# A change to a kernel

A Trainium2 kernel in raw Bass. Each change is traced through the code before it is run; then its result is given, and at the end why.

## The inputs

From the reference program:

~~~python
kernel_name = 'mk_decoder_preln_d2_seqx_r4_00a3cb'
~~~

The reference program's inputs, by name, type and shape:

~~~text
x: float32 [4, 512, 256]
ctx_1024: float32 [4, 1024, 256]
L0_attn_Wq: float32 [256, 256]
L0_attn_bq: float32 [256]
L0_attn_Wk: float32 [256, 256]
L0_attn_bk: float32 [256]
L0_attn_Wv: float32 [256, 256]
L0_attn_bv: float32 [256]
L0_xattn_gamma_media: float32 [256]
L0_xattn_beta_media: float32 [256]
L0_xattn_gamma_lat: float32 [256]
L0_xattn_beta_lat: float32 [256]
L0_xattn_Wq: float32 [256, 1024]
L0_xattn_bq: float32 [1024]
L0_xattn_Wkv: float32 [256, 2048]
L0_xattn_bkv: float32 [2048]
L0_xattn_Wo: float32 [1024, 256]
L0_xattn_bo: float32 [256]
L0_ffn_w1: float32 [1024, 256]
L0_ffn_conv_w: float32 [1024, 1, 3]
L0_ffn_conv_b: float32 [1024]
L0_ffn_w2: float32 [256, 1024]
L1_attn_Wq: float32 [256, 256]
L1_attn_bq: float32 [256]
L1_attn_Wk: float32 [256, 256]
L1_attn_bk: float32 [256]
L1_attn_Wv: float32 [256, 256]
L1_attn_bv: float32 [256]
L1_attn_Wo: float32 [256, 256]
L1_attn_bo: float32 [256]
L1_xattn_Wq: float32 [256, 256]
L1_xattn_bq: float32 [256]
L1_xattn_Wk: float32 [256, 256]
L1_xattn_bk: float32 [256]
L1_xattn_Wv: float32 [256, 256]
L1_xattn_bv: float32 [256]
L1_xattn_Wo: float32 [256, 256]
L1_xattn_bo: float32 [256]
L1_ffn_Wg: float32 [256, 8]
L1_ffn_bg: float32 [8]
L1_ffn_W1: float32 [8, 256, 256]
L1_ffn_b1: float32 [8, 256]
L1_ffn_W2: float32 [8, 256, 256]
L1_ffn_b2: float32 [8, 256]
~~~

## The kernel

This version passes the check below. Parts that the changes do not touch are left out, as marked.

~~~python
import concourse.bass as bass
import numpy as np
from concourse import mybir
from contextlib import ExitStack
F32 = mybir.dt.float32
F16 = mybir.dt.float16
BF16 = mybir.dt.bfloat16
ALU = mybir.AluOpType
ACT = mybir.ActivationFunctionType
AX = mybir.AxisListType
B, S, D = 4, 512, 256
NCTX = 1024
P = 128
NT = S // P
# ... lines 15 to 19 left out
NKV = NCTX + S
KT_TILES = NKV // P
LH, LD = 16, 16
HC = 3
GROUPS = 4
# ... lines 25 to 52 left out
ROW, _n = {}, 0
for _name, _w in [("abv", D), ("xbo", D), ("sbo", D), ("cbo", D), ("bg", NE), ("order", NE)]:
    ROW[_name] = _n
    _n += _w
NROW = _n
class Signal:
    def __init__(self, nc, ctx, name, per_batch=0, credit=0):
        self.sem = ctx.enter_context(nc.semaphore(name))
        self.per_batch, self.credit = per_batch, credit
    def at(self, b, n):
        return b * self.per_batch + n + self.credit
class Order:
    def __init__(self, eng, sem):
        self.eng, self.sem, self.n = eng, sem, 0
    def mark(self, ins):
        self.n += 1
        ins.then_inc(self.sem, 1)
    def wait(self, lag=0):
        self.eng.wait_ge(self.sem, self.n - lag)
    def link(self, ins):
# ... lines 73 to 79 stand in the diff
            return c_.enter_context(nc.sbuf_tensor(name, shape, dt))
        def sig(name, per_batch=0, credit=0):
            return Signal(nc, c_, name, per_batch, credit)
        wh, wl = sb("wh", [P, NW], F16), sb("wl", [P, NW], F16)
        tern = sb("tern", [P, 2, DC * HID], F16)
        x = sb("x", [P, NT, D])
        y = sb("y", [P, NT, D])
        y_pad = (sb("yT_hi", [P, DC, S + 2 * BL], F16), sb("yT_lo", [P, DC, S + 2 * BL], F16))
        yT = tuple(t[:, :, BL:BL + S] for t in y_pad)
        akT_pad = (sb("akT_hi", [P, DC, S + 2 * BL], F16), sb("akT_lo", [P, DC, S + 2 * BL], F16))
        col = sb("col", [P, NCOL])
        row = sb("row", [P, NROW])
        b2 = sb("b2", [NE, D])
        b2h, b2l = sb("b2h", [NE, D], F16), sb("b2l", [NE, D], F16)
        mask = sb("mask", [P, 4, 2 * P], BF16)
        rope_q = sb("rope_q", [P, 2, S])
        rope_k = sb("rope_k", [P, 2, NCTX])
        ident = sb("ident", [P, P])
        ident16 = sb("ident16", [P, P], F16)
        st = sb("st", [P, NT, 6])
# ... lines 100 to 102 left out
        c_st = sb("c_st", [P, NCTX // P, 6])
        c_mv = sb("c_mv", [P, NCTX // P, 2])
        c_ve = sb("c_ve", [P, NCTX // P])
        c_rstd = sb("c_rstd", [P, NCTX // P])
# ... lines 107 to 116 left out
        rl = sb("rl", [P, NT, LH // GROUPS])
        warm = sb("warm", [P, 4])
        sel = sb("sel", [P, 4, 4, P], F16)
        k_pad = sb("k_pad", [P, 1])
        sh_lo = sb("sh_lo", [P, 1])
        ARENA = 96 * 1024 + 512
        arena = sb("arena", [P, ARENA // 4])
        class Layout:
            def __init__(self, at=0):
                self.at = at
            def take(self, shape, dt=F32):
                n = int(np.prod(shape)) * (4 if dt == F32 else 2)
# ... lines 129 to 147 left out
        caff = Layout(69632).take([4, S])
        zT = Layout(77824).pair([DC, S])
        ctx_tok = Layout(81920).take([NCTX // P, D])
        lay = Layout(14336)
        aff = lay.take([2, S])
        aqT = lay.pair([DC, S])
        akT = tuple(t[:, :, BL:BL + S] for t in akT_pad)
# ... lines 155 to 164 left out
        qT = [lay.pair([S]) for _ in range(2)]
# ... lines 166 to 168 left out
        rt_o = lay.take([S])
        assert lay.at <= 57344
        lay = Layout(69632)
        oT = lay.pair([XH, S])
# ... lines 173 to 178 left out
        conv = lay.take([HB, S])
        g = lay.take([NM, S])
        gt = lay.take([2, HID])
        gi = lay.take([2, HID], F16)
        gq = lay.take([NM, S], F16)
        lay = Layout()
        crT = lay.pair([DC, NCTX])
        dq = lay.pair([DC, S])
        dk = lay.pair([DC, NCTX])
        kr = [lay.take([2, S]) for _ in range(2)]
        assert lay.at <= 28672
        lay = Layout(57344)
        kr += [lay.take([2, S]) for _ in range(2)]
        rt = lay.take([2, 2, S])
        lay = Layout(32768)
        qs = lay.take([LH // 2, S], F16)
        VW = LD + 1
        v17 = lay.take([NCTX // P, LH, VW])
        o32 = lay.take([2, S])
# ... lines 198 to 200 left out
        craw = arena[:, lay.at // 4:lay.at // 4 + DC * NCTX].rearrange("p (a b) -> p a b", a=DC)
        pr_ = lay.take([RING, S])
        ks = lay.take([LH // 2, NCTX], F16)
        assert lay.at == 98304
        sh = lay.take([2, P], F16)
        lay = Layout()
        ew = lay.take([2 * NE, 2, HE], F16)
        ewc = ew.rearrange("p a b c -> p (a b c)")
        raw = [arena[:, HE * (k + 1):HE * (k + 2)] for k in range(2 * NE - 1)] + [raw_last]
        hg = lay.take([2, DC, S])
        hgT = [lay.pair([DC, S]) for _ in range(2)]
        lg = lay.take([6, NT, NE])
        mT = lay.take([S], F16)
        assert lay.at <= 53760
        ps = c_.enter_context(nc.psum_tensor("ps", [P, 8, 512], F32))
        def banks(k, n):
            return ps[:, k:k + n, :].rearrange("p k n -> p (k n)")
        const_in, mask_in_s, mask_set, table_in, pads_set = (sig("const_in"), sig("mask_in"), sig("mask_set"), sig("table_in"),
                                                          sig("pads_set"))
        w_in = [sig(f"w_in{i}") for i in range(WCH)]
        w_hi, w_lo, b2_hi = sig("w_hi"), sig("w_lo"), sig("b2_hi")
        t_in, t_sum, t_all, t_done = sig("t_in"), sig("t_sum"), sig("t_all"), sig("t_done")
        y_in = sig("y_in", 16)
        x_in, craw_in, raw_in = sig("x_in", 16), sig("craw_in", 16), sig("raw_in", 32)
# ... lines 225 to 231 stand in the diff
        c_t, c_aff, c_hi, c_lo = sig("c_t", 4), sig("c_aff", 4), sig("c_hi", 4), sig("c_lo", 4)
        n_var, n_rs, n_ready = sig("n_var", 1), sig("n_rs", 1), sig("n_ready", NT)
        n_t, n_hi, n_lo = sig("n_t", DC), sig("n_hi", DC), sig("n_lo", DC)
        aff_done = sig("aff_done", 1)
        a_proj, a_q, a_hi, a_lo = sig("a_proj", 4), sig("a_q", 2), sig("a_hi", 4), sig("a_lo", 4)
        av_mm, av_hi, av_lo = sig("av_mm", 3), sig("av_hi", 3), sig("av_lo", 3)
        a_scores, a_max, a_exp = sig("a_scores", 2), sig("a_max", 2), sig("a_exp", 2)
        a_pt, a_pthi, a_ptlo, a_out = sig("a_pt", 2), sig("a_pthi", 2), sig("a_ptlo", 2), sig("a_out", 2)
        NU = 7 * XH
        NTI = NT * XH
        u_mm, u_hi, u_lo = sig("u_mm", NU), sig("u_hi", NU), sig("u_lo", NU, 1)
        s_mm, s_max, s_exp, s_rs = sig("s_mm", NTI), sig("s_max", NTI), sig("s_exp", NTI), sig("s_rs", NTI)
        s_hi, s_lo = sig("s_hi", NTI), sig("s_lo", NTI)
        th_in, tl_in = ([sig(f"{n_}{k}", 16 * NTI // 2) for k in range(2)] for n_ in ("th_in", "tl_in"))
        o_mm, o_q, o_hi, o_lo = sig("o_mm", NTI), sig("o_q", XH + 1), sig("o_hi", XH + 1), sig("o_lo", XH + 1)
        xo_mm, xo_added = sig("xo_mm", 2), sig("xo_added", 2)
        h_mm, h_mid, h_conv, h_silu = sig("h_mm", NM), sig("h_mid", NM), sig("h_conv", NM), sig("h_silu", NM)
        g_scale, g_scaled = sig("g_scale", NT), sig("g_scaled", NT)
        g_t, g_quant, gq_t, gq_done = sig("g_t", NT), sig("g_quant", NT), sig("gq_t", NT), sig("gq_done", NT)
        f_mm, f_added = sig("f_mm", NT), sig("f_added", NT)
        lq_mm, lq_hi, lq_lo = sig("lq_mm", 4), sig("lq_hi", 4), sig("lq_lo", 4)
# ... lines 253 to 255 left out
        kp_hi, kp_first_lo, kp_later_hi, kp_lo = sig("kp_hi", 2), sig("kp_first_lo", 1), sig("kp_later_hi", 2), sig("kp_lo", 3)
        rp_mm, rp_mul, rp_sum, rp_hi, rp_lo = sig("rp_mm", 2), sig("rp_mul", 2), sig("rp_sum", 2), sig("rp_hi", 2), sig("rp_lo", 2)
        lv_mm, lv_hi = sig("lv_mm", 6), sig("lv_hi", 6)
        ones_set = sig("ones_set", 1)
        sl_mm, sl_free, nm_done = sig("sl_mm", 2 * 112), sig("sl_free", 110), sig("nm_done", 2 * GROUPS)
        sh_in = sig("sh_in", 2 * GROUPS * 16)
        b_mm, b_exp, pv_mm = sig("b_mm", 192), sig("b_exp", 192), sig("pv_mm", 8 * 48)
        o_copied = sig("o_copied", 2 * GROUPS)
# ... lines 264 to 279 left out
        def rows4(v_, n=NT):
            return v_.unsqueeze(1).to_broadcast([P, n, v_.shape[-1]])
# ... lines 282 to 295 left out
        XS = float(np.float32(XD ** -0.5))
# ... lines 297 to 299 left out
        class Mode:
# ... lines 301 to 327 left out
            def part(self, a):
                g_, r = divmod(a, self.per_group)
                pp, r = divmod(r, NT * self.nch)
                i, ch = divmod(r, self.nch)
                return g_, pp, i, ch
        SELF_SELECT, SELF_VALUE = (2, 4, 6, 7, 8, 9, 10), (3, 5, 11, 12)
        CROSS_SELECT, CROSS_VALUE, CROSS_KEY = (3, 7, 11, 13, 14, 15, 16), (5, 6, 8, 9, 10, 12, 18, 19), (1, 2, 4)
        MODES = [Mode(0, 1, 0, 0, 0), Mode(1, 2, 39, 40, 64)]
        assert [m.n_slots for m in MODES] == [39, 71]
        block = c_.enter_context(nc.Block())
        @block.sync
        def _(sp):
            def load_context(t):
                sp.dma_start(ctx_tok, ctx_dram[bass.ds(t, 1)].rearrange("b (i p) d -> p (b i) d", p=P)).then_inc(c_in.sem, 16)
            sp.sem_inc(x_out.sem, 1)
            for k in range(2):
                sp.dma_start(tstage[k], tern_in[k]).then_inc(t_in.sem, 16)
            for k in range(WCH):
                if k == 2:
                    for dst, src in [(col, col_in), (row, row_in), (b2, b2_in), (ident, ident_in), (ident16, ident16_in)]:
                        sp.dma_start(dst[:], src).then_inc(const_in.sem, 16)
                if k == 4:
                    load_context(0)
                if k == 5:
                    sp.dma_start(mask_raw, mask_in).then_inc(mask_in_s.sem, 16)
                sp.dma_start(stage[:, k, :], w_dram[:, WC * k:WC * k + WC]).then_inc(w_in[k].sem, 16)
            for dst, src in [(rope_q, rope_q_in), (rope_k, rope_k_in)]:
                sp.dma_start(dst[:], src).then_inc(table_in.sem, 16)
            sp.wait_ge(w_lo.sem, WCH + 1)
            sp.wait_ge(t_done.sem, 2)
            def transpose_hi(b, n, s_, later):
                sp.wait_ge(s_hi.sem, s_hi.at(b, n + 1))
                if later:
                    sp.wait_ge(o_mm.sem, o_mm.at(b, n - 1))
                sp.dma_start_transpose(xpT[s_][0], xq[s_][0]).then_inc(th_in[s_].sem, 16)
            def transpose_lo(b, n, s_):
                sp.wait_ge(s_lo.sem, s_lo.at(b, n + 1))
                sp.dma_start_transpose(xpT[s_][1], xq[s_][1]).then_inc(tl_in[s_].sem, 16)
            for b in range(B):
                sp.wait_ge(x_out.sem, x_out.at(b, 0))
                sp.dma_start(x[:], x_dram[bass.ds(b, 1)].rearrange("b (i p) d -> p (b i) d", p=P)).then_inc(x_in.sem, 16)
                for n in range(2):
                    transpose_hi(b, n, n, False)
                    transpose_lo(b, n, n)
                for it in range(NTI // 2 - 1):
                    for s_ in range(2):
                        transpose_hi(b, 2 * it + 2 + s_, s_, True)
# ... lines 375 to 388 stand in the diff
                    if g_ == GROUPS - 1 and b < B - 1:
                        sp.wait_ge(b_mm.sem, b_mm.at(b, MODES[1].tile0 + MODES[1].tiles // 2))
                        load_context(b + 1)
                    shift_rows(MODES[1], g_)
                sp.wait_ge(e_added.sem, e_added.at(b, NE))
                sp.dma_start(out[bass.ds(b, 1)].rearrange("b (i p) d -> p (b i) d", p=P), x[:]).then_inc(x_out.sem, 16)
            sp.wait_ge(x_out.sem, x_out.at(B, 0))
        @block.gpsimd
        def _(pool):
            nc.gpsimd.memset(ones, 1.0).then_inc(pads_set.sem, 1)
            for t in (*y_pad, *akT_pad):
                nc.gpsimd.memset(t[:, :, 0:BL], 0.0).then_inc(pads_set.sem, 1)
                nc.gpsimd.memset(t[:, :, BL + S:], 0.0).then_inc(pads_set.sem, 1)
            nc.gpsimd.memset(sel[:], 0.0).then_inc(pads_set.sem, 1)
            pool.wait_ge(const_in.sem, 16 * 5)
            pool.wait_ge(mask_in_s.sem, 16)
            nc.gpsimd.tensor_copy(mask[:], mask_raw).then_inc(mask_set.sem, 1)
            def key_sum(b, j):
                if j < 2:
                    pool.wait_ge(kp_table.sem, kp_table.at(b, 2 * j + 2))
# ... lines 409 to 411 left out
            def key_lo(b, j):
                c, t0 = j // 2, 512 * (j % 2)
                nc.gpsimd.tensor_tensor(dk[1][:, c, t0:t0 + 512], kr[j][:, 0, :], dk[0][:, c, t0:t0 + 512], ALU.subtract)\
                  .then_inc(kp_lo.sem, 1)
            def later_keys(b, j):
# ... lines 417 to 422 left out
                nc.gpsimd.tensor_copy(dk[0][:, c, t0:t0 + 512], kr[j][:, 0, :]).then_inc(kp_later_hi.sem, 1)
# ... lines 424 to 463 left out
            for b in range(B):
                for k in range(5):
# ... lines 466 to 468 left out
                    for part in range(NORM_PARTS[k]):
                        at = slice(n * part, n * part + n)
                        pool.wait_ge(var_ready.sem, var_ready.at(b, NORM_AT[k] + part + 1))
# ... lines 472 to 490 left out
        def _(pe):
            mm = nc.tensor.matmul
            def product(out_, pairs):
                last, n = None, len(pairs)
                for k, ((lh, ll), (rh, rl_)) in enumerate(pairs):
# ... lines 496 to 499 left out
            def first_product(b, k, out_, pairs, y_left, hi_=y_hi, lo_=y_lo):
                for c, ((lh, ll), (rh, rl_)) in enumerate(pairs):
# ... lines 502 to 504 left out
                for c, ((lh, ll), (rh, rl_)) in enumerate(pairs):
# ... lines 506 to 582 left out
            def unit(b, h, par, k, free, bank=7):
# ... lines 584 to 588 left out
                elif k == 3:
                    last = product(ps[:, bank, :], [(W("xq", c, h * XD, XD), both(cT, slice(None), c, slice(NCTX, NKV)))
# ... lines 591 to 672 left out
            def latent(b):
                unit(b, 0, 0, FIRST[3], 2, FIRST_BANK[3])
                transpose_y(b, 0, LAT_AT)
                queries = [(W("xq", c, 0, XD), both(cT, slice(None), c, slice(NCTX, NKV))) for c in (1, 0)]
# ... lines 677 to 689 left out
            def bitnet(b):
# ... lines 691 to 700 left out
                for m in range(NM):
                    if m >= HB:
                        pe.wait_ge(h_conv.sem, h_conv.at(b, m - HB + 1))
                    for part in range(2):
                        for c in range(DC):
                            if m == 0:
                                half = (y_hi, y_lo)[part]
                                pe.wait_ge(half.sem, half.at(b, 2 * 1 + c + 1))
                            last = mm(ps[:, H_BANK[m % HB], :], tern[:, 0, HID * c + P * m:HID * c + P * m + P],
                                      yT[part][:, c, :], start=(c + part == 0), stop=(c + part == 2))
# ... lines 711 to 725 left out
                            pe.wait_ge(g_scaled.sem, g_scaled.at(b, 1))
                        if j >= 2:
                            pe.wait_ge(gq_done.sem, gq_done.at(b, j - 1))
                        dst = ps[:, GQ_BANK[j % 2], :].bitcast(F16)
                        for m in range(NM):
                            last = nc.tensor.transpose(dst[:, P * m:P * m + P], gi[:, j % 2, P * m:P * m + P], ident16[:])
                        last.then_inc(gq_t.sem, 1)
                    if j >= 1:
                        i = j - 1
                        pe.wait_ge(gq_done.sem, gq_done.at(b, i + 1))
                        if i == 0:
                            pe.wait_ge(g_scaled.sem, g_scaled.at(b, 2))
                        if i >= 2:
                            pe.wait_ge(f_added.sem, f_added.at(b, i - 1))
                        for m in range(NM):
                            last = mm(ps[:, F_BANK[i % 2], 0:D], gq[:, m, P * i:P * i + P], tern[:, 1, D * m:D * m + D],
                                      start=(m == 0), stop=(m == NM - 1))
                        last.then_inc(f_mm.sem, 1)
            def score_slot(b, mode, a):
# ... lines 745 to 753 stand in the diff
                    rows = slice(64 * e, 64 * e + 64)
                    mm(ps[:, 2 * (z % 2) + e, :], qs[rows, 2 * g_ + pp, P * i:P * i + P],
                       ks[rows, 2 * g_ + pp, 512 * ch:512 * ch + 512], start=True, stop=True).then_inc(sl_mm.sem, 1)
            def shift_slot(b, mode, g_):
                z = mode.z_shift[g_]
                last = mode.z_score[(g_ + 1) * mode.per_group - 1]
                pe.wait_ge(nm_done.sem, nm_done.at(b, GROUPS * mode.m + g_ + 1))
                pe.wait_ge(sl_free.sem, sl_free.at(b, mode.slot0 + max(z - 1, last + 1)))
                mm(ps[0:32, 2 * (z % 2), 0:P], nm32[:, g_ % 2].rearrange("p e r n -> p (e r n)"), ident[:],
                   start=True, stop=True).then_inc(sl_mm.sem, 2)
            def slots(b, mode, a0, a1):
                for a in range(a0, a1):
                    score_slot(b, mode, a)
                    if a and a % mode.per_group == 0:
                        shift_slot(b, mode, a // mode.per_group - 1)
            def turned_scores(b, mode, t, j):
# ... lines 770 to 776 stand in the diff
                    pe.wait_ge(sh_in.sem, sh_in.at(b, 16 * (GROUPS * mode.m + g_ + 1)))
                if n >= 3:
                    pe.wait_ge(b_exp.sem, b_exp.at(b, mode.tile0 + n - 2))
                rows = slice(64 * e, 64 * e + 64)
                mm(ps[:, 4 + n % 3, :], ks[rows, 2 * g_ + pp, P * kt:P * kt + P], qs[rows, 2 * g_ + pp, :],
                   start=True, stop=True).then_inc(b_mm.sem, 1)
            def weigh(b, mode, t, half):
                g_, kt = t // mode.nkt, t % mode.nkt
                if half == 0:
                    pe.wait_ge(b_exp.sem, b_exp.at(b, mode.tile0 + 4 * t + 4))
                    if t == 0:
                        pe.wait_ge(lv_hi.sem, lv_hi.at(b, (2, 6)[mode.m]))
                    if kt == 0 and g_:
                        pe.wait_ge(o_copied.sem, o_copied.at(b, GROUPS * mode.m + g_))
                cols = slice(S // 2 * half, S // 2 * half + S // 2)
                for j in range(4):
                    mm(ps[32 * j:32 * j + VW, 7, cols], v17[:, kt, 4 * g_ + j, :], pr_[:, (4 * t + j) % RING, cols],
                       start=(kt + half == 0), stop=(kt == mode.nkt - 1 and half == 1), skip_group_check=True)\
                        .then_inc(pv_mm.sem, 1)
            def output_slot(b, mode, g_):
                z = mode.z_output[g_]
                pe.wait_ge(sl_free.sem, sl_free.at(b, mode.slot0 + z - 1))
                pe.wait_ge(o_copied.sem, o_copied.at(b, GROUPS * mode.m + g_ + 1))
# ... lines 800 to 806 left out
            def first_self_products(b):
                sides = [W(name, c, 0, P) for name in ("sk", "sq") for c in range(DC)]
                for j in range(2):
                    for c in range(DC):
                        pe.wait_ge(y_hi.sem, y_hi.at(b, 2 * 2 + c + 1))
                        for part in range(2):
                            mm(ps[:, 4 + j, :], sides[2 * j + c][part], yT[0][:, c, :], start=(c + part == 0), stop=False)
# ... lines 814 to 818 left out
            def self_value(b, i):
                if i == 0:
                    pe.wait_ge(lq_lo.sem, lq_lo.at(b, 2 * DC))
                last = product(ps[:, 6 + i // 2, D * (i % 2):D * (i % 2) + D],
                               [(both(yT, slice(None), c, slice(P * i, P * i + P)), W("sv", c, 0, D)) for c in range(DC)])
                if i % 2:
                    last.then_inc(lv_mm.sem, 1)
            def cross_value(b, i):
# ... lines 827 to 829 left out
                    pe.wait_ge(lv_hi.sem, lv_hi.at(b, 2 + i // 2))
                last = product(ps[:, 7, D * (i % 2):D * (i % 2) + D],
                               [(both(crT, slice(None), c, slice(P * i, P * i + P)), W("cv", c, 0, D)) for c in range(DC)])
                if i % 2:
                    last.then_inc(lv_mm.sem, 1)
            def key_product(b, j, parts=(0, 1)):
                m, t0 = j // 2, 512 * (j % 2)
                for s_ in parts:
                    if j >= 2 and j + s_ > 2:
                        pe.wait_ge(kp_raw.sem, kp_raw.at(b, 2 * (j - 2) + s_))
                    last = product(ps[:, KEY_BANK[j][s_], :], [(W(("ck", "cks")[s_], c, P * m, P),
                                                                both(crT, slice(None), c, slice(t0, t0 + 512))) for c in range(DC)])
                    last.then_inc(kp_mm.sem, 1)
            def select(d_, src, kinds, p_, t0):
                c, jj = divmod(p_, 4)
                for part in range(2):
                    last = mm(d_, sel[:, kinds + part, jj, :], src[part][:, c, t0:t0 + 512], start=(part == 0), stop=(part == 1))
                return last
            def select_k(b, m_, p_):
                if p_ % 4 == 0:
# ... lines 850 to 856 stand in the diff
                    pe.wait_ge(rp_mul.sem, rp_mul.at(b, 2))
                bank = 0 if m_ and p_ == 0 else 4
                for ch in range(1 + m_):
                    last = select(ps[:, bank + ch, :], dk, 0, p_, 512 * ch)
                last.then_inc(sel_mm.sem, 1)
            def select_q(b, m_, p_):
                if p_ % 4 == 0:
                    split, n = ((lq_lo, 2 * (p_ // 4) + 2), (rp_lo, 1 + p_ // 4))[m_]
                    pe.wait_ge(split.sem, split.at(b, n))
                if p_:
                    pe.wait_ge(q_st.sem, q_st.at(b, LH // 2 * m_ + p_))
                elif m_:
                    pe.wait_ge(kp_table.sem, kp_table.at(b, 4))
                select(ps[:, 5 + m_, :], dq, 2, p_, 0).then_inc(sel_mm.sem, 1)
            def between_self(b, a):
# ... lines 872 to 878 stand in the diff
            def between_cross(b, a):
                if a in CROSS_KEY:
# ... lines 881 to 887 stand in the diff
            def attend(b, m_):
                mode = MODES[m_]
                for a in range(mode.upto(0)):
                    slots(b, mode, a, a + 1)
                    (between_self, between_cross)[m_](b, a)
                for t in range(mode.steps):
                    for half in range(2):
                        for j in range(2):
                            turned_scores(b, mode, t, 2 * half + j)
                        slots(b, mode, mode.upto(2 * t + half), mode.upto(2 * t + half + 1))
                        if 2 * t + half == mode.last_shift:
                            shift_slot(b, mode, GROUPS - 1)
                        if mode.output_after(2 * t + half) is not None:
                            output_slot(b, mode, mode.output_after(2 * t + half))
                        if t >= 2:
                            weigh(b, mode, t - 2, half)
                    if t == mode.steps - 2:
                        pe.wait_ge(sl_free.sem, sl_free.at(b, mode.slot0 + mode.n_slots))
                        transpose_chunk(0, 0)
                for t in range(mode.steps - 2, mode.steps):
                    for half in range(2):
                        weigh(b, mode, t, half)
                output_slot(b, mode, GROUPS - 1)
# ... lines 911 to 922 left out
            def self_attention(b):
# ... lines 924 to 929 left out
                select_k(b, 0, 0)
                select_q(b, 0, 0)
                attend(b, 0)
            def first_query(b):
                for s_, name in enumerate(("cq", "cqs")):
                    for c in range(DC):
                        pe.wait_ge(y_hi.sem, y_hi.at(b, 2 * 4 + c + 1))
                        for part in range(2):
                            mm(ps[:, 2 + s_, :], W(name, c, 0, P)[part], yT[0][:, c, :], start=(c + part == 0), stop=False)
                for s_, name in enumerate(("cq", "cqs")):
# ... lines 940 to 943 left out
            def second_query(b):
                pe.wait_ge(kp_table.sem, kp_table.at(b, 2))
                for s_, name in enumerate(("cq", "cqs")):
                    last = product(ps[:, 4 + s_, :], [(W(name, c, P, P), both(yT, slice(None), c)) for c in range(DC)])
                last.then_inc(rp_mm.sem, 1)
            def cross_attention(b):
# ... lines 950 to 955 left out
                select_k(b, 1, 0)
                select_q(b, 1, 0)
                attend(b, 1)
            def expert_hidden(b, e, par):
                for m in range(DC):
                    last = product(ps[:, 2 * par + m, :],
                                   [(tuple(ewc[:, bass.ds(2 * e * EW + HE * part + D * c + P * m, P)] for part in range(2)),
                                     both(zT, slice(None), c)) for c in range(DC)])
                    last.then_inc(e_h.sem, 1)
            def expert_out(b, e, par):
# ... lines 966 to 968 left out
                for i in range(NT):
                    last = product(ps[:, OUT_BANK[e] + i // 2, D * (i % 2):D * (i % 2) + D],
                                   [(both(hgT[par], slice(None), c, slice(P * i, P * i + P)),
                                     tuple(ewc[:, bass.ds(2 * e * EW + 2 * HE + HE * part + D * c, D)] for part in range(2)))
# ... lines 973 to 1030 left out
        def _(act):
# ... lines 1032 to 1179 left out
            def values_hi(b, n, t, bank):
                act.wait_ge(lv_mm.sem, lv_mm.at(b, n + 1))
                A(v17[:, 2 * t:2 * t + 2, :, 0:LD], ps[:, bank, :].rearrange("p (t h d) -> p t h d", t=2, d=LD), ACT.Copy)\
                    .then_inc(lv_hi.sem, 1)
            def attend(b, m_):
                mode = MODES[m_]
# ... lines 1186 to 1190 left out
                for n in range(mode.tiles):
                    g_, past = divmod(n - 4 * 2, 4 * mode.nkt)
                    if g_ >= 1 and past == 0:
                        copy_output(g_ - 1)
                    act.wait_ge(b_mm.sem, b_mm.at(b, mode.tile0 + n + 1))
                    if n >= RING:
                        act.wait_ge(pv_mm.sem, pv_mm.at(b, 8 * (mode.step0 + (n - RING) // 4 + 1)))
                    A(pr_[:, n % RING, :], ps[:, 4 + n % 3, :], ACT.Exp).then_inc(b_exp.sem, 1)
                split_hi(b, 3 + 2 * m_, yT, bias=("sbv", "cbv")[m_], only=(0,))
                copy_output(GROUPS - 1)
                split_hi(b, 3 + 2 * m_, yT, bias=("sbv", "cbv")[m_], only=(1,))
            def key_hi(b, j):
                act.wait_ge(kp_sum.sem, kp_sum.at(b, j + 1))
                A(dk[0][:, 0, 512 * j:512 * j + 512], kr[j][:, 0, :], ACT.Copy).then_inc(kp_hi.sem, 1)
            def key_raw(b, j, s_):
                act.wait_ge(kp_mm.sem, kp_mm.at(b, 2 * j + s_ + 1))
                A(kr[j][:, s_, :], ps[:, KEY_BANK[j][s_], :], ACT.Identity, bias=C(("cbk", "cbks")[s_], 1)).then_inc(kp_raw.sem, 1)
            def first_query_hi(b):
                act.wait_ge(rp_sum.sem, rp_sum.at(b, 1))
                A(dq[0][:, 0, :], rt[:, 0, 0, :], ACT.Copy).then_inc(rp_hi.sem, 1)
            def self_hi(b, j):
                act.wait_ge(lq_mm.sem, lq_mm.at(b, j + 1))
                c = j // 2
# ... lines 1214 to 1224 stand in the diff
                split_hi(b, 2, yT)
                self_hi(b, 0)
                self_hi(b, 1)
                stacked_k(b, 0, 0)
                self_hi(b, 2)
# ... lines 1230 to 1236 stand in the diff
                values_hi(b, 1, 1, 7)
                attend(b, 0)
            def cross_attention(b):
                key_hi(b, 0)
                split_hi(b, 4, yT)
                key_hi(b, 1)
                first_query_hi(b)
                key_raw(b, 2, 0)
                stacked_k(b, 1, 0)
                key_raw(b, 2, 1)
                key_raw(b, 3, 0)
# ... lines 1248 to 1254 stand in the diff
                values_hi(b, 5, 3, 7)
                attend(b, 1)
            def routed(b):
                if b < B - 1:
                    context_affine(b + 1)
                load_table(3, ACT.Gelu)
                split_hi(b, 6, zT)
                if b < B - 1:
                    context_hi(b + 1)
                for e in range(NE):
                    if e == 1:
                        act.wait_ge(r_oT.sem, r_oT.at(b, 1))
                        A(mT[0:NE, :], ps[0:NE, 5, :], ACT.Copy).then_inc(r_mT.sem, 1)
                    if e == 5 and b < B - 1:
                        next_hi(b + 1)
                    act.wait_ge(e_split.sem, e_split.at(b, 2 * (e // 2)))
                    for m in range(DC):
                        act.wait_ge(e_h.sem, e_h.at(b, 2 * e + m + 1))
                        A(hg[:, e % 2, m, :], ps[:, 2 * (e % 2) + m, :], ACT.Gelu, bias=C("b1", e * DC + m)).then_inc(e_gelu.sem, 1)
                if b < B - 1:
# ... lines 1275 to 1283 left out
        def _(dve):
# ... lines 1285 to 1546 left out
            def bitnet(b):
# ... lines 1548 to 1561 left out
                def before_tap(m):
                    dve.wait_ge(h_mid.sem, h_mid.at(b, m + 1))
                    dst = conv[:, m % HB, 1:S]
                    own.mark(STT(dst, ps[:, H_BANK[m % HB], 0:S - 1], taps[:, 3 * m:3 * m + 1], dst, ALU.mult, ALU.add))
                def after_tap(m):
                    dst = conv[:, m % HB, 0:S - 1]
                    STT(dst, ps[:, H_BANK[m % HB], 1:S], taps[:, 3 * m + 2:3 * m + 3], dst, ALU.mult, ALU.add).then_inc(h_conv.sem, 1)
# ... lines 1569 to 1574 left out
                def row_scales(i):
                    dve.wait_ge(g_t.sem, g_t.at(b, i + 1))
                    return scales(quant[:, 1, :, i:i + 1], banks(G_BANK[i], 2).unsqueeze(1), mw[:, 1:2], g_scale)
# ... lines 1578 to 1606 left out
            def max_slot(b, mode, a):
                z = mode.z_score[a]
                g_, pp, i, ch = mode.part(a)
                dve.wait_ge(sl_mm.sem, sl_mm.at(b, 2 * (mode.mm0 + z + 1)))
                V.tensor_reduce(nmx[:, g_ % 2, ch, :, pp, i], ps[:, 2 * (z % 2):2 * (z % 2) + 2, :], AX.X, ALU.max, negate=True)\
                    .then_inc(sl_free.sem, 1)
                if (a + 1) % mode.per_group == 0:
                    dve.wait_ge(sl_free.sem, sl_free.at(b, mode.slot0 + z + 1))
                    by_ch = [nmx[:, g_ % 2, k].rearrange("p e c i -> p e (c i)").unsqueeze(2).to_broadcast([P, 2, 2, 2 * NT])
# ... lines 1616 to 1621 left out
            def shift_split(b, mode, g_):
                z, n = mode.z_shift[g_], GROUPS * mode.m + g_
# ... lines 1624 to 1634 left out
            def outputs(b, mode, g_):
# ... lines 1636 to 1639 left out
                o = ps[:, 2 * (z % 2), :].rearrange("p (i j d) -> p i j d", i=NT, j=LH // GROUPS)
                own.link(V.reciprocal(rl[:], o[:, :, :, LD]))
                d0 = D // GROUPS * g_
                TT(y[:, :, d0:d0 + D // GROUPS].rearrange("p i (j d) -> p i j d", d=LD), o[:, :, :, 0:LD],
                   rl[:].unsqueeze(3).to_broadcast([P, NT, LH // GROUPS, LD]), ALU.mult)\
                    .then_inc((sl_free if g_ < GROUPS - 1 else y_ready).sem, 1)
# ... lines 1646 to 1649 left out
            def first_key_lo(b):
                dve.wait_ge(kp_hi.sem, kp_hi.at(b, 1))
                TT(dk[1][:, 0, 0:512], kr[0][:, 0, :], dk[0][:, 0, 0:512], ALU.subtract).then_inc(kp_first_lo.sem, 1)
            def rotate_query(b, m):
                dve.wait_ge(rp_mm.sem, rp_mm.at(b, m + 1))
                for s_, name in enumerate(("cbq", "cbqs")):
# ... lines 1656 to 1664 left out
            def attend(b, m_):
                mode = MODES[m_]
# ... lines 1667 to 1672 left out
                for t in range(mode.steps):
                    slots(b, mode, mode.upto(2 * t), mode.upto(2 * t + 1))
                    if 2 * t == mode.last_shift:
                        shift_split(b, mode, GROUPS - 1)
# ... lines 1677 to 1679 left out
                    if 2 * t + 1 == mode.last_shift:
                        shift_split(b, mode, GROUPS - 1)
# ... lines 1682 to 1684 left out
                add_rows(("sbo", "cbo")[m_])
                outputs(b, mode, GROUPS - 1)
                for c in range(DC):
                    split_lo(b, 3 + 2 * m_, yT, bias=("sbv", "cbv")[m_], only=(c,))
                    if m_ == 0:
                        key_table(b, 0, c)
                for i in range(NT + 1):
                    if i < NT:
                        dve.wait_ge(lx_mm.sem, lx_mm.at(b, NT * m_ + i + 1))
                        TT(x[:, i, :], ps[:, TILE_BANK[i], 0:D], x[:, i, :], ALU.add).then_inc(lx_added.sem, 1)
                    if i == NT - 1:
                        pair_moments(b, 0)
                    if i >= 1:
                        dve.wait_ge(lx_added.sem, lx_added.at(b, NT * m_ + i))
                        stats(x, i - 1)
                pair_moments(b, 1)
            def self_lo(b, j):
                dve.wait_ge(lq_hi.sem, lq_hi.at(b, j + 1))
                c = j // 2
# ... lines 1704 to 1710 stand in the diff
                split_lo(b, 2, yT)
                V.memset(v17[:, :, :, LD:VW], 1.0).then_inc(ones_set.sem, 1)
                self_lo(b, 0)
                self_lo(b, 1)
                first_q(b, 0)
                attend(b, 0)
            def cross_attention(b):
                normalise(b, 3, x, y)
                first_key_lo(b)
                split_lo(b, 4, yT)
                for s_ in range(2):
                    key_table(b, 1, s_)
                rotate_query(b, 0)
                first_query_sum(b)
                first_query_lo(b)
                first_q(b, 1)
                attend(b, 1)
            def split_hidden(b, e, par):
                dve.wait_ge(e_gelu.sem, e_gelu.at(b, 2 * e + 2))
# ... lines 1730 to 1738 left out
            def routed(b):
# ... lines 1740 to 1744 left out
                own.link(TT(lg[:, 2], lg[:, 0], lg[:, 1, :, 0:1].to_broadcast([P, NT, NE]), ALU.is_ge))
                own.link(TT(lg[:, 3], lg[:, 2], rows4(R("order", NE)), ALU.mult))
                own.link(V.tensor_reduce(lg[:, 1, :, 1], lg[:, 3], AX.X, ALU.max))
                own.link(TT(lg[:, 4], lg[:, 3], lg[:, 1, :, 1:2].to_broadcast([P, NT, NE]), ALU.is_equal))
# ... lines 1749 to 1786 left out
            own.mark(V.tensor_reduce(sh_lo[:], pad[:, 0, :, HC], AX.X, ALU.add))
            own.link(V.tensor_reduce(k_pad[:], pad[:, 1, :, HC], AX.X, ALU.add))
            own.link(TT(k_pad[:], k_pad[:], sh_lo[:], ALU.subtract))
            own.mark(TS_(k_pad[:], k_pad[:], 64.0, None, ALU.mult))
# ... lines 1791 to 1809 left out
    k, n = w.shape
    return w.reshape(k // P, P, n).transpose(1, 0, 2).reshape(P, -1)
def columns(v_):
    return v_.reshape(-1, P).T
def swap_halves(w):
    s = w.shape
    return w.reshape(s[:-1] + (LH, 2, LD // 2))[..., ::-1, :].reshape(s)
def window_mask():
    q, c = np.arange(P)[:, None], np.arange(2 * P)[None, :]
    near = (c // BL >= q // BL) & (c // BL <= q // BL + 2)
    m = np.zeros((P, 4, 2 * P), np.float32)
    for p_ in range(4):
        token = P * p_ - BL + c
        m[:, p_, :] = np.where(near & (token >= 0) & (token < S), 0.0, -1e30)
    return m
def rope_table(n, scale):
    inv = np.float32(1.0) / np.float32(10000.0) ** (np.arange(0, LD, 2, dtype=np.float32) / np.float32(LD))
    t = np.arange(n, dtype=np.float32)
    f = np.outer(np.float32(10.0) * (t / np.float32(n)), inv).astype(np.float32)
    cos, sin = np.cos(f).T, np.sin(f).T
# ... lines 1830 to 1835 stand in the diff
    i = {k: np.asarray(v_) for k, v_ in inputs.items()}
    names = dict(aq="L0_attn_Wq", ak="L0_attn_Wk", av="L0_attn_Wv", xq="L0_xattn_Wq", xkv="L0_xattn_Wkv",
                 xo="L0_xattn_Wo", g="L1_ffn_Wg")
    names_t = dict(sq="L1_attn_Wq", sk="L1_attn_Wk", sv="L1_attn_Wv", so="L1_attn_Wo", cq="L1_xattn_Wq",
                   ck="L1_xattn_Wk", cv="L1_xattn_Wv", co="L1_xattn_Wo")
    w = {k: i[n] for k, n in names.items()}
    w |= {k: i[n].T for k, n in names_t.items()}
    w["cqs"], w["cks"] = swap_halves(w["cq"]), swap_halves(w["ck"])
    weights = np.concatenate([chunks(w[k]) for k, _, _ in RESIDENT], 1)
    experts = np.concatenate([chunks(i[n][e]) for e in range(NE) for n in ("L1_ffn_W1", "L1_ffn_W2")], 1)
    ternary = np.stack([chunks(i["L0_ffn_w1"].T), chunks(i["L0_ffn_w2"].T)])
    bkv = i["L0_xattn_bkv"]
    cbq, cbk = i["L1_xattn_bq"], i["L1_xattn_bk"]
    cw = i["L0_ffn_conv_w"][:, 0, :].reshape(NM, P, 3).transpose(1, 0, 2).reshape(P, -1)
    cols = [columns(i["L0_attn_bq"]), columns(i["L0_attn_bk"]), columns(i["L0_xattn_bq"]), columns(bkv[:XIN]),
            columns(bkv[XIN:]), columns(i["L0_xattn_gamma_media"]), columns(i["L0_xattn_beta_media"]),
            columns(i["L0_xattn_gamma_lat"]), columns(i["L0_xattn_beta_lat"]), cw, columns(i["L0_ffn_conv_b"]),
            columns(i["L1_attn_bq"]), columns(i["L1_attn_bk"]), columns(i["L1_attn_bv"]), columns(cbq),
            columns(swap_halves(cbq)), columns(cbk), columns(swap_halves(cbk)), columns(i["L1_xattn_bv"]),
            columns(i["L1_ffn_b1"].reshape(-1)), np.full((P, 4), -0.5, np.float32), np.full((P, 1), ROUND, np.float32)]
    rows = np.concatenate([i["L0_attn_bv"], i["L0_xattn_bo"], i["L1_attn_bo"], i["L1_xattn_bo"], i["L1_ffn_bg"],
                           np.arange(NE, 0, -1, dtype=np.float32)])
    arrays = {
        "x": i["x"], "ctx": i["ctx_1024"], "ctx_t": i["ctx_1024"].transpose(0, 2, 1), "weights": weights,
# ... lines 1860 to 1866 stand in the diff
    aps = [nc.dram_tensor(k, v_.shape, mybir.dt.from_np(v_.dtype), kind="ExternalInput").ap() for k, v_ in arrays.items()]
    out = nc.dram_tensor("out", (B, S, D), F32, kind="ExternalOutput").ap()
    decoder(nc, *aps, out)
    r = run_bass_kernel_spmd(nc, [arrays], core_ids=[0])
    return r.results[0]["out"]
~~~

## The check

Each version is built for the chip and then run in the instruction-level simulator with its race detector on. The run must end, and the outputs must be finite and agree with the reference within bounds. A version can fail by a data race, a semaphore race, a deadlock, NaN or inf, wrong values, a read of memory that it has not written, or a refusal by the build. The simulator fills memory that was never written with NaN and refuses most reads of bytes that still belong to an earlier tile. The race detector takes semaphore waits and drains, with what follows from them, as order. Queue order serves between TensorE's matmuls and transposes, except in the row-tile case below; on another engine it does not order a compute instruction's write after an earlier compute instruction's read, whatever the distance. It also counts as data races, when nothing orders them, two engines on one PSUM bank and 32-partition quadrant, reads included; two matmuls from different row tiles of one tiling mode into one bank and quadrant; and two Pool instructions in which different Q7 cores both read or both write the same 16 partitions, the cores being counted from each operand's start partition. A wait on an engine's compute instruction covers its earlier compute instructions. Most reads of SBUF or PSUM bytes last written under another tensor's name are refused, padding included.

## Change 1, to the kernel above

~~~diff
--- before.py
+++ after.py
@@ -73,7 +73,7 @@
         self.mark(ins)
         self.wait()
 def decoder(nc, x_dram, ctx_dram, ctxT_dram, w_dram, moe_in, tern_in, col_in, row_in, b2_in, mask_in,
-            rope_q_in, rope_k_in, ident_in, ident16_in, out):
+            rope_q_in, rope_k_in, ident_in, ident16_in, k_pad_in, out):
     c_ = ExitStack()
     with c_:
         def sb(name, shape, dt=F32):
@@ -225,7 +225,9 @@
         ew_hi, ew_lo = sig("ew_hi", 2 * NE), sig("ew_lo", 2 * NE)
         x_out = sig("x_out", 16, 1)
         sel_set = sig("sel_set")
-        sel_mm, k_st, q_st = sig("sel_mm", 32), sig("k_st", LH), sig("q_st", LH)
+        sel_mm, k_st, q_st = sig("sel_mm", 20), sig("k_st", 4), sig("q_st", LH)
+        pad_in = sig("pad_in", 16)
+        ks_in = [None, None] + [sig(f"ks_in{p_}", 2 * 48) for p_ in range(2, 8)]
         var_ready, rstd_ready = sig("var_ready", 10), sig("rstd_ready", 10)
         y_ready, y_t, y_hi, y_lo = sig("y_ready", 22), sig("y_t", 14), sig("y_hi", 14), sig("y_lo", 14)
         c_in, c_var, c_rs, c_ready = sig("c_in", 16), sig("c_var", 1), sig("c_rs", 2), sig("c_ready", 2 * NT)
@@ -375,14 +377,38 @@
                         transpose_lo(b, 2 * it + 2 + s_, s_)
                 sp.wait_ge(xo_added.sem, xo_added.at(b, 2))
                 sp.dma_start(craw, ctxT_dram[bass.ds(b, 1)].rearrange("b (c p) t -> p (b c) t", p=P)).then_inc(craw_in.sem, 16)
+                sp.dma_start(ks[HC:P:4, 2:8, :], k_pad_in.unsqueeze(1).to_broadcast([P // 4, 6, NCTX])).then_inc(pad_in.sem, 16)
+                def stack_keys(m_, p_):
+                    c, jj = divmod(p_, 4)
+                    n = (S, NCTX)[m_]
+                    for copy, part in enumerate((0, 0, 1)):
+                        sp.dma_start(ks[copy:P:4, p_, 0:n], dk[part][32 * jj:32 * jj + 32, c, 0:n]).then_inc(ks_in[p_].sem, 16)
                 def shift_rows(mode, g_):
                     sp.wait_ge(sl_free.sem, sl_free.at(b, mode.slot0 + mode.z_shift[g_] + 1))
                     sp.dma_start(qs[HC:P:32, 2 * g_:2 * g_ + 2, :], sh[0:32, g_ % 2, :]).then_inc(sh_in.sem, 16)
-                for g_ in range(GROUPS):
+                sp.wait_ge(lq_lo.sem, lq_lo.at(b, 1))
+                for p_ in range(2, 4):
+                    stack_keys(0, p_)
+                sp.wait_ge(lq_lo.sem, lq_lo.at(b, 3))
+                for p_ in range(4, 6):
+                    stack_keys(0, p_)
+                shift_rows(MODES[0], 0)
+                for p_ in range(6, 8):
+                    stack_keys(0, p_)
+                for g_ in range(1, GROUPS):
                     shift_rows(MODES[0], g_)
+                sp.wait_ge(kp_first_lo.sem, kp_first_lo.at(b, 1))
+                sp.wait_ge(kp_lo.sem, kp_lo.at(b, 1))
+                for p_ in range(2, 4):
+                    stack_keys(1, p_)
                 shift_rows(MODES[1], 0)
-                for done, n in ((lv_mm, 6), (k_st, LH), (q_st, LH)):
+                sp.wait_ge(kp_lo.sem, kp_lo.at(b, 3))
+                for p_ in range(4, 8):
+                    stack_keys(1, p_)
+                for done, n in ((lv_mm, 6), (k_st, 4), (q_st, LH)):
                     sp.wait_ge(done.sem, done.at(b, n))
+                for p_ in range(2, 8):
+                    sp.wait_ge(ks_in[p_].sem, ks_in[p_].at(b, 96))
                 sp.dma_start(arena[:, HE:HE * 2 * NE], moe_in[:, 0:HE * (2 * NE - 1)]).then_inc(raw_in.sem, 16)
                 sp.dma_start(raw_last, moe_in[:, HE * (2 * NE - 1):HE * 2 * NE]).then_inc(raw_in.sem, 16)
                 for g_ in range(1, GROUPS):
@@ -745,9 +771,14 @@
                 z = mode.z_score[a]
                 g_, pp, i, ch = mode.part(a)
                 if i + ch == 0:
-                    n = LH // 2 * mode.m + 2 * g_ + pp + 1
-                    pe.wait_ge(k_st.sem, k_st.at(b, n))
-                    pe.wait_ge(q_st.sem, q_st.at(b, n))
+                    p_ = 2 * g_ + pp
+                    if p_ < 2:
+                        pe.wait_ge(k_st.sem, k_st.at(b, 2 * mode.m + p_ + 1))
+                    else:
+                        pe.wait_ge(ks_in[p_].sem, ks_in[p_].at(b, 48 * (mode.m + 1)))
+                        if p_ == 2 and mode.m == 0:
+                            pe.wait_ge(pad_in.sem, pad_in.at(b, 16))
+                    pe.wait_ge(q_st.sem, q_st.at(b, LH // 2 * mode.m + p_ + 1))
                 if z >= 2:
                     pe.wait_ge(sl_free.sem, sl_free.at(b, mode.slot0 + z - 1))
                 for e in range(2):
@@ -770,7 +801,7 @@
                 n, g_, kt = 4 * t + j, t // mode.nkt, t % mode.nkt
                 pp, e = divmod(j, 2)
                 if t + j == 0:
-                    pe.wait_ge(k_st.sem, k_st.at(b, LH // 2 * (mode.m + 1)))
+                    pe.wait_ge(k_st.sem, k_st.at(b, 2 * (mode.m + 1)))
                     pe.wait_ge(q_st.sem, q_st.at(b, LH // 2 * (mode.m + 1)))
                     pe.wait_ge(lv_hi.sem, lv_hi.at(b, (1, 5)[mode.m]))
                 if kt + j == 0:
@@ -850,7 +881,7 @@
                     split, n = ((lq_lo, 2 * (p_ // 4) + 1), (kp_lo, 1 + 2 * (p_ // 4)))[m_]
                     pe.wait_ge(split.sem, split.at(b, n))
                 if p_:
-                    pe.wait_ge(k_st.sem, k_st.at(b, LH // 2 * m_ + p_))
+                    pe.wait_ge(k_st.sem, k_st.at(b, 2 * m_ + p_))
                 elif m_:
                     pe.wait_ge(kp_first_lo.sem, kp_first_lo.at(b, 1))
                 if m_ and p_ == 1:
@@ -872,7 +903,8 @@
                 if a == 1:
                     self_product(b, 3)
                 elif a in SELF_SELECT:
-                    select_k(b, 0, SELF_SELECT.index(a) + 1)
+                    if a == SELF_SELECT[0]:
+                        select_k(b, 0, 1)
                     select_q(b, 0, SELF_SELECT.index(a) + 1)
                 elif a in SELF_VALUE:
                     self_value(b, SELF_VALUE.index(a))
@@ -881,7 +913,8 @@
                     n = CROSS_KEY.index(a) + 1
                     key_product(b, 2 + n // 2, (n % 2,))
                 elif a in CROSS_SELECT:
-                    select_k(b, 1, CROSS_SELECT.index(a) + 1)
+                    if a == CROSS_SELECT[0]:
+                        select_k(b, 1, 1)
                     select_q(b, 1, CROSS_SELECT.index(a) + 1)
                 elif a in CROSS_VALUE:
                     cross_value(b, CROSS_VALUE.index(a))
@@ -1214,11 +1247,11 @@
                 A((dk[0][:, c, 0:S], dq[0][:, c, :])[j % 2], ps[:, 4 + j, :], ACT.Identity, bias=C(("sbk", "sbq")[j % 2], c))\
                     .then_inc(lq_hi.sem, 1)
             def stacked_k(b, m_, p_):
-                act.wait_ge(sel_mm.sem, sel_mm.at(b, LH * m_ + 2 * p_ + 1))
+                act.wait_ge(sel_mm.sem, sel_mm.at(b, 10 * m_ + 2 * p_ + 1))
                 n = (S, NCTX)[m_]
                 A(ks[:, p_, 0:n], banks(0 if m_ and p_ == 0 else 4, 1 + m_), ACT.Identity, bias=k_pad[:]).then_inc(k_st.sem, 1)
             def stacked_q(b, m_, p_):
-                act.wait_ge(sel_mm.sem, sel_mm.at(b, LH * m_ + 2 * p_ + 2))
+                act.wait_ge(sel_mm.sem, sel_mm.at(b, 10 * m_ + (2 * p_ + 2 if p_ < 2 else p_ + 3)))
                 A(qs[:, p_, :], ps[:, 5 + m_, :], ACT.Copy, scale=(LD ** -0.5, 1.0)[m_]).then_inc(q_st.sem, 1)
             def self_attention(b):
                 load_table(2, ACT.Exp)
@@ -1230,7 +1263,8 @@
                 self_hi(b, 3)
                 act.wait_ge(ones_set.sem, ones_set.at(b, 1))
                 for p_ in range(1, 8):
-                    stacked_k(b, 0, p_)
+                    if p_ == 1:
+                        stacked_k(b, 0, 1)
                     stacked_q(b, 0, p_)
                     if p_ == 2:
                         values_hi(b, 0, 0, 6)
@@ -1248,7 +1282,8 @@
                 for p_ in range(1, 8):
                     if 2 <= p_ <= 4:
                         values_hi(b, p_, p_ - 2, 7)
-                    stacked_k(b, 1, p_)
+                    if p_ == 1:
+                        stacked_k(b, 1, 1)
                     stacked_q(b, 1, p_)
                     if p_ == 1:
                         key_raw(b, 3, 1)
@@ -1704,7 +1739,7 @@
                 hi, lo = (t[:, c, 0:S] for t in (dk, dq)[j % 2])
                 STT(lo, ps[:, 4 + j, :], C(("sbk", "sbq")[j % 2], c), hi, ALU.add, ALU.subtract).then_inc(lq_lo.sem, 1)
             def first_q(b, m_):
-                dve.wait_ge(sel_mm.sem, sel_mm.at(b, LH * m_ + 2))
+                dve.wait_ge(sel_mm.sem, sel_mm.at(b, 10 * m_ + 2))
                 TS_(qs[:, 0, :], ps[:, 5 + m_, :], (LD ** -0.5, 1.0)[m_], None, ALU.mult).then_inc(q_st.sem, 1)
             def self_attention(b):
                 normalise(b, 2, x, y)
@@ -1830,6 +1865,10 @@
     c = np.tile(np.concatenate([cos, cos]), (P // LD, 1))
     s = np.tile(np.concatenate([-sin, sin]), (P // LD, 1))
     return (np.stack([c, s], 1) * scale).astype(np.float32)
+def key_pads():
+    pads = np.zeros((P // 4, NCTX), np.float16)
+    pads[0::16], pads[8::16] = -64.0, 64.0
+    return pads
 def kernel(**inputs):
     import concourse.bacc as bacc
     from concourse.bass_utils import run_bass_kernel_spmd
@@ -1860,7 +1899,7 @@
         "experts": experts, "ternary": ternary, "cols": np.concatenate(cols, 1),
         "rows": np.broadcast_to(rows, (P, NROW)), "b2": i["L1_ffn_b2"], "window": window_mask(),
         "rope_q": rope_table(S, LD ** -0.5), "rope_k": rope_table(NCTX, 1.0),
-        "eye": np.eye(P, dtype=np.float32), "eye16": np.eye(P, dtype=np.float16),
+        "eye": np.eye(P, dtype=np.float32), "eye16": np.eye(P, dtype=np.float16), "k_pad": key_pads(),
     }
     arrays = {f"in_{k}": np.ascontiguousarray(v_) for k, v_ in arrays.items()}
     nc = bacc.Bacc("TRN2", target_bir_lowering=False, num_devices=1)
~~~

### Trace

1. The hunks in order.
 - `decoder` gains the DRAM input `k_pad_in`.
 - `sel_mm` goes from 32 to 20 per batch and `k_st` from `LH` = 16 to 4. New are `pad_in` (16 per batch) and `ks_in[2..7]` (96 per batch each).
 - SP: a pad DMA into `ks[HC:P:4, 2:8, :]`, `stack_keys` DMAs from `dk` to `ks`, and new waits before the expert load.
 - PE: `score_slot`, `turned_scores`, `select_k` and the `between_*` functions take the new counts.
 - ACT: `stacked_k` runs only for p_ 0 and 1, and the `sel_mm` indices change.
 - DVE: the `first_q` index changes.
 - Host: `key_pads`, and "k_pad" appended to `arrays`.

2. Count `sel_mm`. Per mode, `select_k` runs for p_ 0 and 1 and `select_q` for 0..7, which makes 10, or 20 per batch. The order is k0=1, q0=2, k1=3, q1=4, q2=5, ..., q7=10. `stacked_k` waits for `10*m_+2*p_+1`: 1 and 3. `stacked_q` waits for 4 at p_=1, and `p_+3` gives 5 at p_=2 and 10 at p_=7. `first_q` waits for 2. All agree.

3. Count `k_st`: two per mode, four per batch. `select_k` at p_=1 waits for `2*m_+1`. `score_slot` waits for `2*m+p_+1`, and `turned_scores` for `2*(m+1)`. Consistent.

4. Count `ks_in[p_]`: three DMAs of 16 per mode, 48, and 96 per batch. PE waits for `48*(m+1)`, the full total of everything issued so far. Can mode 1's increments fill mode 0's 48? Mode 1's DMAs are issued on SP after the shifts of mode 0 and after `kp_lo` at 1. Those follow mode-0 scores with `p_`=2..7, since `z_shift[3]` follows the scores of group 3 through `nm_done`. So PE's wait at 48 is already past, and no mixture arises. Three DMAs in flight on one semaphore with a wait for their total is sound: the Trainium skill on DMA says that only the full count means all landed.

5. Layout of ks: rows 4r+copy, r=0..31. Source row 32*jj+r of chunk c is feature 16*h+d with two heads in 32 rows, so r=16*e+d lands at partition 64*e+4*d+copy. The score's `rows = slice(64*e, 64*e+64)` agrees, with head 8c+2jj+e and p_=4c+jj. Copies are (hi, hi, lo) and row 3 is the pad. The old `sel` kinds for keys use index 0 and 1 for parts, built in left-out lines; whether it is hi, hi, lo there is not printed. The product needs q rows in a matching pattern (hi, lo, hi), which a three-term split implies, so (0,0,1) is plausible. `select(..., dk, 0, ...)` adds hi and lo parts into fp32 PSUM, then writes F16; each row holds one part exactly. The printed lines do not fix the order.

6. Pad value. `key_pads` puts -64 at r=0 and 16, and +64 at r=8 and 24. Row index r gives d=0 → -64 and d=8 → 64. The old `k_pad` is `pad[:,1,:,HC]` sum minus `sh_lo`, times 64. `shift_rows` writes `qs[HC:P:32, ...]`: partitions 3, 35, 67, 99. Those are r=0, 8, 16, 24. In each 64-row half, two shift rows, d=0 and d=8, one at -64 and one at +64, as hi/lo or max/min pieces. The signs rest on `sh_lo` in left-out lines: `k_pad = 64*(k_pad - sh_lo)`, so opposite signs fit.

7. Are the pad rows kept? Stack DMAs write `copy` 0..2 only, and `stacked_k` writes only p_ 0 and 1. The pad DMA per batch covers 2..7 over all of NCTX. It is waited for by PE at `pad_in` 16 per batch at p_=2, mode 0. Mode 1 and later scores follow it on PE.

8. What lies under `ks` at batch time? `ks` is in `arena` at 98304-16384=81920, length 8*1024*2=16384. Views there or near: `ctx_tok` at 81920 (8*256*4 = 8192, to 90112), `zT` at 77824 (two halves of 2*512*2=2048 each, to 81920 together), `oT` in the layout from 69632, and `craw` in the ring area. Bytes are all one tensor `arena`, so names do not differ.

9. Is the pad DMA early enough to collide? It is issued right after `craw`, whose only wait is `xo_added` at 2, the end of block-0 cross attention. Block-1's bitnet FFN then uses `conv`, `g`, `gt`, `gi`, `gq`. `oT` in the layout from 69632 is `lay.pair([XH, S])`; the `conv` layout starts in left-out lines 173 to 178. If it starts at 69632 or near: `conv` HB*2048, `g` NM*2048, `gt` 2*HID*4, `gi` 2*HID*2, `gq` NM*1024. With HID=NM*128, these are NM*2048 + NM*1024 + NM*512 + NM*1024 plus conv.

10. Does that reach 81920? HID is left out; `banks(G_BANK[i], 2)` spans 1024 columns, so HID=1024 and NM=8, giving 16384+8192+4096+8192=36864 plus conv. `GQ_BANK` as F16 holds P*m up to 1024, one bank, which agrees. From 61440 minus conv to 98304, or wherever the layout starts, the total is at least 36864 in an arena of 98816 bytes. Could it start low, below 45056, so that all ends under 81920? `craw` is loaded at that same moment, during bitnet, into the region where `pr_` starts. So the author put the FFN buffers away from `craw`: `craw` takes DC*NCTX*4=8192 bytes from `lay.at`. `pr_` starts there too, since `craw` is taken without advancing; `pr_` is RING*1024. 

11. Form the sums. `qs` starts at 32768 and takes 8192; `v17` takes 8*16*17*4 = 8704 and `o32` 4096, reaching 53760. `pr_` ends at 81920, so `craw` starts between 53760 and there. With a ring of twelve 2048-byte tiles (the two-step lag of `weigh` needs about that many) it starts at 57344 and ends at 65536. FFN buffers above 65536 would need 36864 bytes plus `conv` out of 33280, which does not fit. So they lie below `craw`. That corrects the doubt of step 9: the pad bytes lie outside the FFN.

12. Earlier users of 81920 and up are `ctx_tok` and block-0 cross-attention buffers. Their results feed PE products behind `xo_mm`, and SP's wait for `xo_added` at 2 follows those. `load_context(b + 1)` writes 81920 to 90112, the `p_` 0..3 slices, only after half of mode 1's tiles; the next pad DMA follows the next `xo_added`.

13. Mode-0 sources: `self_lo` j=0 writes `dk[1]` chunk 0 after `lq_hi`, and j=2 writes chunk 1. SP waits for `lq_lo` at 1 before p_ 2 and 3, and at 3 before p_ 4 to 7. Both halves are written.

14. Mode-1 sources: chunk 0 needs `kp_first_lo` (DVE, columns 0:512) and `kp_lo` 1 (Pool, 512:1024); chunk 1 needs `kp_lo` 3. These are the counts that `select_k` used.

15. Does a mode-1 stack DMA overwrite `ks` while mode-0 `turned_scores` still reads it? `first_key_lo` comes on DVE after mode 0's `outputs`, which depends on the final output product after every `weigh`. SP's `kp_first_lo` wait closes it. Conversely, ACT's `key_hi` overwrites `dk` after mode 0's last tiles, and PE had waited for `ks_in[7]` at 48 by then.

16. Deadlock: mode 0 has 8 scores per group. PE needs p_=2 at a=8, p_=4 at a=16, p_=6 at a=24. SP issues p_ 2..5, waits for shift 0 (PE issues it after a=8), then p_ 6 and 7. In mode 1, 16 per group: p_=2 at a=16, shift 0 after a=16, p_=4 at a=32. SP's `kp_lo` 3 depends on key products at a=1, 2, 4. No cycle.

17. PSUM: the dropped `select_k` calls used banks 4 and 5. `turned_scores` waits for both remaining `k_st` and all eight `q_st`, so ACT has left banks 4, 5 and 6. `key_raw(b, 3, 1)` precedes `stacked_q` p_=2 on ACT and is covered by `q_st`.

18. Expert load over `dk`: SP waits for `ks_in[p_]` at 96 for all six, plus `k_st` 4, `q_st` 16, `lv_mm` 6. Reads have ended.

19. Legality: DMA operands with partition step 4 resemble the printed step 32 in `shift_rows`; dim 0 carries partitions. The pad source is float16 like `ks`, with 2 KiB runs; destination elements are named once. The argument order matches, with "k_pad" after "eye16".

20. The forecast is a pass. The riskiest access is the early pad DMA into the arena, closed by the `xo_added` wait and the sums of step 11. The copy order and pad signs, which left-out lines fix, leave some risk of wrong values.

Verdict before the run: it passes the check (chance of passing: 75 in 100).

### Result

The version failed with a data race.

~~~text
RaceCondition: Single-core race (core 0)
WRITE(arena) without proper synchronization with prior op READ(arena) which is Pool instruction #43, but this WRITE is only synchronized with Pool instructions through #38.
Prior Instruction I-1079 :  PL TensorTensor wait:S[kp_later_hi]>=1 out=[dt.float16@arena_set+9216:[[49408, 128], [1, 512]]] in=[dt.float32@arena_set+14336:[[24704, 128], [1, 512]], dt.float16@arena_set+7168:[[49408, 128], [1, 512]]] op=AluOpType.subtract  update:S[kp_lo]++1
Current Instruction I-21513 : ACT Activation wait:S[b_mm]>=65 out=[dt.float32@arena_set+14336:[[24704, 128], [1, 512]]] in=[dt.float32@ps_set+2048:[[4096, 128], [1, 512]], 0, 1, 0] func=ActivationFunctionType.Exp  update:S[b_exp]++1
~~~

## Trying a fix

ACT's first `Exp` of cross attention (`b_mm` >= 65, n = 0) writes `pr_[:, 0, :]` at element 14336, byte 57344. `kr[2]` starts there, and Pool's `key_lo(b, 2)`, #43, still reads it; ACT is ordered behind Pool only through #38. Before, `select_k(b, 1, 4)` made PE wait for `kp_lo` at 3 at a = 13, ahead of all turned scores. The guard `if a == CROSS_SELECT[0]` drops that call. Now SP waits for it, and PE inherits it only through `ks_in[4]` at a = 32, after the turned scores have begun. A repair must order the first ring write behind all later-key work, covering `kr[3]` under slots 2 and 3 too. `turned_scores` is the place: its matmul releases the `Exp`. Mode 0 keeps `lq_lo` at 4 through `select_q`.

~~~diff
--- before.py
+++ after.py
@@ -803,4 +803,6 @@
                 if t + j == 0:
                     pe.wait_ge(k_st.sem, k_st.at(b, 2 * (mode.m + 1)))
+                    if mode.m:
+                        pe.wait_ge(kp_lo.sem, kp_lo.at(b, 3))
                     pe.wait_ge(q_st.sem, q_st.at(b, LH // 2 * (mode.m + 1)))
                     pe.wait_ge(lv_hi.sem, lv_hi.at(b, (1, 5)[mode.m]))
~~~

PE passes `kp_lo` at 3 before the first mode-1 turned score, so `b_mm` carries Pool's reads of `kr[2]` and `kr[3]` to ACT's `Exp`. No deadlock is expected: the key products come at a = 1, 2 and 4, and the same wait formerly stood at a = 13. The count is three per batch. What remains is whatever the race hid: the copy order and pad signs, likely set in left-out lines, and the reuse of `ks` in later batches. Chance of passing: 82 in 100.

The patched version passed the check.

The run confirms that one wait clears the race, and that the copy order, pad signs and reuse of `ks` hold in the check; it was not run on a chip. The patch cures the fault and keeps the change. The try asked more than the race needs when it put the first ring write behind all later-key work: tiles 0 and 1 reuse only `kr[2]`, yet at 3 they also wait for `key_lo(b, 3)`, as they did before the change. That a = 32 comes after the first turned scores rests on `upto`, which is left out; the race message bears it out. A wait on ACT before its first mode-1 `Exp` would also do.

## Why change 1 failed

The deciding rule is the Trainium skill's overview: engines run in parallel and synchronise only through semaphores. ACT's order behind Pool was borrowed: PE took it from a wait meant for `dk`, and its later increments of `sel_mm` and `b_mm` passed it on. A chip could therefore overwrite `kr[2]` before Pool reads it and spoil `dk[1]`; not run.

The trace in hindsight. No step listed the waits that left with the dropped `select_k` calls. Step 17 treated those calls as PSUM users only: "the dropped `select_k` calls used banks 4 and 5". Step 14 said of the new SP waits "These are the counts that `select_k` used", which is true, but it did not ask whether moving a wait from PE to SP keeps its order for the other engines.

Steps 10 and 11 together even placed `pr_` at 57344, where `craw` starts, yet never set it against `kr += [lay.take([2, S]) for _ in range(2)]` after `Layout(57344)`. Step 15 asked about overwriting `ks` and `dk`, not `kr`. Asking which PE wait lets ACT's first mode-1 `Exp` reuse that scratch would have led to the removed wait.

Step 11's placement of the FFN buffers was conjecture, and step 20 ranked the pad DMA as riskiest; the patched version keeps the pad DMA unchanged. Two slips in steps 9 and 10 did not decide the run. Step 9 called the bitnet FFN block 1's, but its weights are `L0_ffn_w1` and `L0_ffn_w2`, so it belongs to block 0. Step 10 gave `pr_` as RING*1024, but `lay.take([RING, S])` in float32 takes RING*2048 bytes, the tile size that step 11 then used.

To carry over. When work moves from one engine to a DMA and takes a semaphore wait with it, check what else that old wait ordered through the engine's later increments, above all the reuse of aliased scratch such as `kr` under `pr_`.
